# A change to a kernel

A Trainium2 kernel in raw Bass. Each change is traced through the code before it is run; then its result is given, and at the end why.

## The inputs

From the reference program:

~~~python
kernel_name = 'mk_xattn_ffn_d1_seqx_r2_444e0b'
~~~

The reference program's inputs, by name, type and shape:

~~~text
x: float32 [4, 2048, 512]
ctx_512: float32 [4, 77, 256]
L0_xattn_Wq: float32 [512, 512]
L0_xattn_bq: float32 [512]
L0_xattn_Wk: float32 [256, 512]
L0_xattn_bk: float32 [512]
L0_xattn_Wv: float32 [256, 512]
L0_xattn_bv: float32 [512]
L0_xattn_Wo: float32 [512, 512]
L0_xattn_bo: float32 [512]
L0_ffn_gate_w: float32 [8, 512]
L0_ffn_expert_w: float32 [8, 512, 512]
~~~

## The kernel

This version passes the check below. Parts that the changes do not touch are left out, as marked.

~~~python
import math
from contextlib import ExitStack
import concourse.bass as bass
from concourse import mybir
F32, F32R, F16, BF16, I32 = (mybir.dt.float32, mybir.dt.float32r, mybir.dt.float16,
                             mybir.dt.bfloat16, mybir.dt.int32)
ALU = mybir.AluOpType
ACT = mybir.ActivationFunctionType
X = mybir.AxisListType.X
P = 128
B, LQ, DM = 4, 2048, 512
LK, DC = 77, 256
H = 16
DK = DM // H
E = 8
EPS = 1e-5
KT = DM // P
CT = DC // P
HG = P // DK
TPC = 4
CH = TPC * P
# ... lines 22 to 25 left out
VR = 96
VC = DK + 1
NTOK = B * LQ
REGION = NTOK + P
# ... lines 30 to 40 left out
STEPS = order("""
# ... lines 42 to 48 left out
SCALAR = order("""
    T0 T1 C0 T2 C1 T3 S00 S01 C2 Q0 S02 S03 C3 S10 S11 Q1 S12 S13 EX0 S20 S21 S22 S23 Q2 X0 S30 S31 Q3 S32 X1 X2 S33 X3
""")
GPSIMD = order("""
# ... lines 53 to 78 stand in the diff
    S32 X1 X2 S33 X3 EX3
""")
GPSIMD_ZERO = order("""
    P02 P03 P12 P13 F P22 P23 P32 P33 A0 A1 A2 A3
# ... lines 83 to 102 left out
SCALAR_END = order("""
    C0 C1 C2 C3 E30 E31 E32 E33 E40 E41 E42 E43 E50 E51 E52 E53 E60 E61 E62 E63 E70 E71 E72 E73
""")
# ... lines 106 to 112 stand in the diff
    return [s for s in table if (s[0] in FRONT and front) or (s[0] in CORE and core) or (s[0] in TAIL and tail)
            or (s[0] in NEXT and new) or (s[0] in SUMS and sums)]
assert VECTOR.index(("GC",)) < VECTOR.index(("GX",))
assert STEPS[-1] == ("M", KT - 1, TPC - 1)
# ... lines 117 to 124 left out
class Chunk:
    def __init__(self, b, c):
        self.b, self.c = b, c
    def plus(self, k):
        return Chunk(self.b, self.c + k)
    @property
    def static(self):
        return isinstance(self.b, int)
    @property
    def n(self):
        return self.b * CPB + self.c
    @property
    def slot(self):
        return self.c % CPB
    @property
    def batch(self):
        return self.b + self.c // CPB
    def is_(self, k):
        return self.static and self.n == k
    def steps(self, table=STEPS):
        i = self.n if self.static else 1
        if i >= NCHUNK - 1 and id(table) in ENDINGS:
            return ENDINGS[id(table)][i - NCHUNK + 1]
        if i < 1:
            return STARTS[id(table)][i + 1]
        return steps_of(i < NCHUNK - 1, i < NCHUNK, True, i < NCHUNK - 2, table, not self.static)
    def number(self, what, kinds):
        own = [s for s in self.steps() if s[0] in kinds]
        first, second, full = (len([s for s in t if s[0] in kinds])
                               for t in (STEPS_FIRST, STEPS_ZERO, steps_of(True, True, True)))
        k = own.index(what)
        if self.is_(-1):
            return k
        if self.is_(0):
            return first + k
        if self.is_(NCHUNK):
            before = len([s for s in STEPS_LAST if s[0] in kinds])
            return first + second + full * (NCHUNK - 2) + before + k
        return (self.n - 1) * full + (first + second + k)
def build(nc, x, ctx, Wq, bq, Wk, bk, Wv, bv, Wo, bo, gate_w, expert_w, out):
    es = ExitStack()
    sems = {}
    def sb(name, shape, dt=F32, stack=es):
        return stack.enter_context(nc.sbuf_tensor(name, shape, dt))
    def sem(name):
        if name not in sems:
            sems[name] = es.enter_context(nc.semaphore(name))
        return sems[name]
    def wait_alone(eng, name, value):
        eng.wait_ge(sem(name), value)
        eng.sem_inc(sem("waited_alone"))
    def steps(eng, name):
        n = [0]
        def do(ins):
            n[0] += 1
            ins.then_inc(sem(name), 1)
            eng.wait_ge(sem(name), n[0])
        return do
# ... lines 183 to 185 left out
    ident = sb("ident", [P, P])
    base = sb("base", [P, E])
# ... lines 188 to 195 left out
    pows = sb("pows", [P, 2, TPC])
# ... lines 197 to 199 left out
    slot = sb("slot", [P, 2, TPC], I32)
# ... lines 201 to 204 left out
    gt = [sa(f"gate_{s}", [P, KT, E], F16) for s in ("hi", "lo")]
    wg = [sa(f"wogate_{s}", [P, KT, E], F16) for s in ("hi", "lo")]
    k_nat = [sa(f"k_nat_{s}", [P, KT, B + 1, LK], F16) for s in ("hi", "lo")]
    k_next = sa("k_next", [P, H, LK], F16)
    k_now = sa("k_now", [P, H, LK], F16)
    k_cur = sa("k_cur", [P, KT, HG * LK], F16)
    v_now = [sa(f"v_now_{s}", [VR, H, VC], F16) for s in ("hi", "lo")]
    v_all = [sa(f"v_all_{s}", [VR, B, H, VC], F16) for s in ("hi", "lo")]
# ... lines 213 to 221 left out
    token = sa("token", [P, TPC])
    bst = sa("bst", [P, TPC, 6])
    mv = sa("mv", [P, TPC, 2])
    ve = sa("ve", [P, TPC])
    rstd = sa("rstd", [P, TPC])
    std = sa("std", [P, 2, TPC])
# ... lines 228 to 240 left out
    SLOT = 2 * KT * DM * 2
    def at(name, shape, dt, where, more=0):
# ... lines 243 to 245 left out
    xt = [slot_at(f"xt_{c}", [P, TPC, DM], F32, k) for c, k in ((0, 1), (1, 2), (2, 0))]
    xt.append(at("xt_3", [P, TPC, DM], F32, "xt3"))
    xn = slot_at("xn", [P, TPC, DM], F32, 3)
    xnT = [slot_at(f"xnT_{s}", [P, KT, CH], F16, 4, n * SLOT // 2) for n, s in enumerate(("hi", "lo"))]
# ... lines 250 to 261 left out
    def scatter(m, pool):
        par = m.slot % 2
        wait_alone(pool, "slot_ready", m.n + 1)
        wait_alone(pool, "pay_stats", m.n + 2)
        for t in range(TPC):
# ... lines 267 to 277 stand in the diff
            ins = tt.tensor_copy(k_cur[j * DK:(j + 1) * DK, :, j * LK:(j + 1) * LK], src)
        ins.then_inc(sem("k_built"), 1)
    def stack_k(tt, b):
        wait_alone(tt, "keys_in", 16 * 3 * HG * b)
        tt.tensor_copy(k_now[0:3 * DK, :, :], k_next[0:3 * DK, :, :]).then_inc(sem("stack_built"), 1)
    def copy_v(b):
        for dst, src in zip(v_now, v_all):
# ... lines 285 to 288 left out
    def load_rows(sp, t, u):
        first = sp.value_load(tab[0:1, 0, bass.ds(t, 1)], min_val=0, max_val=E * REGION)
        sp.dma_start(row[:, u, :], rows[bass.ds(first, P), :]).then_inc(sem(f"row_in{u}"), 16)
    with ExitStack() as st:
        q_st = at("q_st", [P, H, CH], F16, "q_st")
        nmT = at("nmT", [H, CH], F16, "nmT")
        pf = at("pf", [LK, HG, CH], F32, "pf")
        pp = [at(f"p_{s}", [VR, 2, HG, CH], F16, "pp", n * 8192) for n, s in enumerate(("hi", "lo"))]
        cc = at("cc", [P, TPC, DM], F32, "cc")
        cT = [at(f"cT_{s}", [P, KT, CH], F16, "cT", n * 4096) for n, s in enumerate(("hi", "lo"))]
# ... lines 299 to 313 left out
        which = late("which", [P, NTILE])
# ... lines 315 to 318 left out
        sbank = [st.enter_context(nc.psum_tensor(f"scoresT{c}", [P, 512], F32)) for c in range(SB)]
        obank = [st.enter_context(nc.psum_tensor(f"pv{c}", [P, 512], F32)) for c in range(2)]
        wbank = [st.enter_context(nc.psum_tensor(f"work{c}", [P, 512], F32)) for c in range(WB)]
# ... lines 322 to 324 left out
        raw_q = at("raw_q", [P, KT, DM], F32, "cc")
        raw_o = at("raw_o", [P, KT, DM], F32, "xt3")
        woT = at("woT", [P, KT, DM], F32, "cT")
        cx = at("cx", [LK, B, DC], F32, "pf")
        raw_k = at("raw_k", [P, CT, DM], F32, "pf", 4096)
        kf = at("kf", [P, KT, B, LK], F32, "q_st")
        raw_v = spare("raw_v", [P, CT, DM], F32, 0)
        cxT = spare("cxT", [P, CT, B, LK], F32, 4096)
# ... lines 333 to 339 left out
        bvec = spare("bvec", [P, 4, KT], F32, 15584)
        BQ, BK, BO, BV = range(4)
        mq = spare("mq", [P, KT + 1], F32, 15648)
        ma = spare("ma", [P, 2], F32, 15680)
        mo = spare("mo", [P, KT], F32, 15712)
        mb = spare("mb", [P, 4], F32, 15744)
# ... lines 346 to 350 left out
        zero = spare("zero", [P, 1], F32, 15936)
# ... lines 352 to 364 left out
        def use(i, *what):
            return i.number(what, BANKED)
# ... lines 367 to 399 left out
        def _(sp):
            def load(dst, src, name):
                sp.dma_start(dst, src).then_inc(sem(name), 16)
            def prologue():
                load(cx[:], ctx.rearrange("b s d -> s b d"), "ld_cx")
                load(raw_k[:], Wk.rearrange("(t p) n -> p t n", p=P), "ld_wk")
                for t in range(TPC):
                    load(xt[0][:, t, :], x[0, t * P:(t + 1) * P, :], "x_in0" if t == TPC - 1 else f"x_first{t}")
                for k in range(KT):
                    load(raw_q[:, k, :], Wq[k * P:(k + 1) * P, :], f"ld_wq{k}")
                load(raw_v[:], Wv.rearrange("(t p) n -> p t n", p=P), "ld_wv")
                load(raw_o[:], Wo.rearrange("(t p) n -> p t n", p=P), "ld_wo")
                load(xt[1][:], xv[1], "x_in1")
                load(bo_rep[:], bo.rearrange("(a n) -> a n", a=1).to_broadcast([P, DM]), "ld_bo_rep")
                with nc.allow_non_contiguous_dma(reason="two bias vectors by feature"):
                    load(bvec[:, BV, :], bv.rearrange("(t p) -> p t", p=P), "ld_bias")
                    load(bvec[:, BO, :], bo.rearrange("(t p) -> p t", p=P), "ld_bias")
                load(xt[2][:], xv[2], "x_in2")
# ... lines 418 to 425 stand in the diff
                sp.dma_start(ebuf[par][:], piece(i.n + 1)).then_inc(sem(f"e_pre{par}"), 16)
            def iteration(i):
                if not i.is_(-1) and not i.is_(NCHUNK):
# ... lines 429 to 434 stand in the diff
                    sp.dma_start(xt[n.slot][:],
                                 xv[bass.ds(n.n, 1), :, :, :].rearrange("a p t d -> p (a t) d"))\
                        .then_inc(sem(f"x_in{n.slot}"), 16)
                if i.slot == 0 and 0 <= (i.n if i.static else 1) < NCHUNK:
                    wait_alone(sp, "stack_built", i.batch + 1)
                    load_keys(sp, i.batch + 1, k_next, "keys_in")
                if not i.static:
# ... lines 442 to 458 stand in the diff
                    for half in range(2):
                        sp.wait_ge(sem(f"q_stacked{half}"), 16 * 3 * HG * NCHUNK)
                    for e in range(E - 1):
                        sp.dma_start(er[e][:], expert_w[e].rearrange("(t p) h -> p t h", p=P))\
# ... lines 463 to 465 left out
            sp.wait_ge(sem("keys_in"), 16 * 3 * HG * B)
            sp.wait_ge(sem("table_ready"), 1)
            sp.wait_ge(sem("padded"), 16 * (E + 1))
            for par in range(2):
                sp.wait_ge(sem(f"scattered{par}"), 16 * TPC * (NCHUNK // 2) + 16)
# ... lines 471 to 473 left out
        def _(pool):
            own = OwnCount(4)
            def do(ins):
                own.done += 1
                ins.then_inc(sem("pool_step"), 1)
                wait_alone(pool, "pool_step", own.value())
            def ln(n):
# ... lines 481 to 490 stand in the diff
                if i.is_(0) and t == 0:
                    pool.wait_ge(sem("work_used"), use(i, "DB") + 1)
                nc.gpsimd.tensor_tensor(xt[i.slot][:, t, :], xt[i.slot][:, t, :], bo_rep[:], ALU.add)\
                    .then_inc(sem("x_plus_bo"), 1)
            def prologue():
                do = steps(pool, "pool_prep")
                do(nc.gpsimd.memset(ident[:], 0.0))
                nc.gpsimd.affine_select(out=ident[:], in_=ident[:], compare_op=ALU.not_equal, fill=1.0, base=0,
                                        pattern=[[-1, P]], channel_multiplier=1).then_inc(sem("ident_ready"), 1)
                nc.gpsimd.memset(ones[:], 1.0).then_inc(sem("ones_ready"), 1)
                nc.gpsimd.memset(pows[:, 0, :], -0.5)
                do(nc.gpsimd.memset(pows[:, 1, :], 0.5))
# ... lines 503 to 511 stand in the diff
                nc.gpsimd.tensor_copy(tri[:], onesf[:])
                nc.gpsimd.iota(base[:], pattern=[[REGION, E]], base=0, channel_multiplier=0,
# ... lines 514 to 528 stand in the diff
                        x_plus_bo(i, *at)
                    elif kind == "P":
                        p_lo(nc.gpsimd, pool, i, *at).then_inc(sem("p_lo_pool"), 1)
                        if at == [KT - 1, HG - 1] and i.slot == CPB - 1 and not i.is_(NCHUNK - 1):
# ... lines 533 to 545 left out
            wait_alone(pool, "scores_ready", H * NCHUNK)
            do = steps(pool, "pool_experts")
            do(nc.gpsimd.iota(region[:], pattern=[[REGION, E]], base=0, channel_multiplier=0,
                              allow_small_or_imprecise_dtypes=True))
            do(nc.gpsimd.iota(row_p[:], pattern=[[0, 1]], base=0, channel_multiplier=1,
                              allow_small_or_imprecise_dtypes=True))
            do(nc.gpsimd.iota(tile[:], pattern=[[1, NTILE]], base=0, channel_multiplier=0,
                              allow_small_or_imprecise_dtypes=True))
# ... lines 554 to 569 left out
        def _(pe):
            HL = ((0, 0), (1, 0), (0, 1))
            def sum_of(dst, pairs):
                for n, (a, b_) in enumerate(pairs):
                    ins = nc.tensor.matmul(dst, a, b_, start=n == 0, stop=n == len(pairs) - 1)
                return ins
            def value_heads(b):
                if b == 0:
                    pe.wait_ge(sem("ld_wv"), 16)
                if b == 1:
                    pe.wait_ge(sem("gT_ready"), 1)
                if b == 3:
# ... lines 582 to 605 stand in the diff
                    nc.tensor.transpose(scale_bank[0:2, 0:P], ma[:], ident[:]).then_inc(sem("a_turned"), 1)
                if kind == "AB":
                    pe.wait_ge(sem("ones_ready"), 1)
                    pe.wait_ge(sem("diag_a"), 1)
                    nc.tensor.matmul(scale_bank[:, P:P + 2], ones[0:2, :], diag_a[:], start=True, stop=True)\
                        .then_inc(sem("a_spread"), 1)
                if kind == "BT":
                    pe.wait_ge(sem("mb_ready"), 1)
                    pe.wait_ge(sem("scale_a"), 1)
                    nc.tensor.transpose(scale_bank[0:4, 0:P], mb[:], ident[:]).then_inc(sem("b_turned"), 1)
                if kind == "BB":
# ... lines 617 to 622 stand in the diff
                return ins
            def used(i, *what):
                pe.wait_ge(sem("work_used"), use(i, *what) + 1)
            def transposed(ps, src):
# ... lines 627 to 629 left out
            def scores(i, g, j):
                n = g * HG + j
                if i.is_(0) and n == 0:
                    pe.wait_ge(sem("v_split"), B)
                    pe.wait_ge(sem("keys_first"), 16 * 3 * HG)
                    pe.wait_ge(sem("k_now_clear"), 1)
                if n == 0:
                    pe.wait_ge(sem("max_stacked"), 16 * (i.n + 1))
                if j == 0 and g % 2 == 0:
                    pe.wait_ge(sem(f"q_stacked{g // 2}"), 16 * 3 * HG * (i.n + 1))
                pe.wait_ge(sem("exp_done"), H * i.n + n + 1)
# ... lines 641 to 643 left out
                    .then_inc(sem("scores_ready"), 1)
# ... lines 645 to 661 left out
            def banked(i, kind, *at):
                k = use(i, kind, *at)
                if i.is_(-1) and k < WB:
                    pe.wait_ge(sem("k_drained"), k + 1)
                else:
                    pe.wait_ge(sem("work_used"), k - WB + 1)
# ... lines 668 to 684 left out
                if kind == "M":
                    g, t = at
                    if t == 0:
                        pe.wait_ge(sem("hi_ready"), i.number(("Q", g), SPLIT) + 1)
                        pe.wait_ge(sem("k_built"), i.plus(1).batch + 1)
                    return nc.tensor.matmul(ps[:, 0:HG * LK], q[0][:, g, t * P:(t + 1) * P], k_cur[:, g, :],
                                            start=True, stop=True)
                if kind == "E":
# ... lines 693 to 695 left out
                    for f in range(KT):
                        ins = nc.tensor.transpose(ps[:, f * P:(f + 1) * P], er[e][:, f, k * P:(k + 1) * P], ident[:])
                    return ins
                if kind == "NM":
                    used(i.plus(-1), "M", KT - 1, TPC - 1)
# ... lines 701 to 711 stand in the diff
                                          [v[:, k, :] for v in w], k == 0, k == KT - 1)
                    return ins
                if kind == "DW":
# ... lines 715 to 755 left out
            def iteration(i):
                for kind, *at in i.steps():
                    if kind == "S":
# ... lines 759 to 772 stand in the diff
            def prologue():
                with nc.allow_non_contiguous_dma(reason="two bias vectors by feature"):
# ... lines 775 to 796 stand in the diff
                act.wait_ge(sem("scale_a"), 1)
                scaled(wq[0][:, :, g * P:(g + 1) * P], raw_q[:, :, g * P:(g + 1) * P], S_WQ).then_inc(sem("wq_hi"), 1)
            def key_hi():
                act.wait_ge(sem("scale_a"), 1)
                act.wait_ge(sem("k_nat_clear"), 1)
                scaled(k_nat[0][:, :, 0:B, :], kf[:], S_K).then_inc(sem("k_hi"), 1)
            def value_hi(b):
                act.wait_ge(sem("scale_b"), 1)
                act.wait_ge(sem("v_clear"), 1)
# ... lines 806 to 808 left out
            def output_weight(k):
                act.wait_ge(sem("scale_b"), 1)
                scaled(wo[0][:, k, :], raw_o[:, k, :], S_WO).then_inc(sem("wo_hi"), 1)
            def bias_columns():
                act.wait_ge(sem("ld_bias"), 2 * 16)
                nc.scalar.activation(bmat[:], bvec[:, BO:BV + 1, :].unsqueeze(3).to_broadcast([P, 2, KT, P]),
                                     ACT.Copy).then_inc(sem("bmat_ready"), 1)
            act.nop().then_inc(sem("exp_done"), SB)
            def normalised_x(n, t):
                if t == 0:
                    act.wait_ge(sem("factors_ready"), n.n + 1)
                nc.scalar.activation(xn[:, t, :], xt[n.slot][:, t, :], ACT.Identity, scale=rstd[:, t:t + 1],
                                     bias=nmr[:, t:t + 1]).then_inc(sem("xn_ready"), 1)
            def sum_piece(i, k):
                par = sum_par(i, k)
                src = ebuf[par][:]
                if i.is_(0) and k >= 2:
                    act.wait_ge(sem(f"e_in{E - 1}"), 16)
                    src = er_pre[:, 2 * par:2 * par + 2, :]
                else:
                    loads = 1 if i.is_(0) else i.b * (CPB // 2) + (i.c + 1) // 2 + 1
                    act.wait_ge(sem(f"e_pre{par}"), 16 * loads)
                if not i.is_(0) or k >= 2:
# ... lines 832 to 838 stand in the diff
                        first[kind](*at)
                    elif kind == "EX":
                        sum_piece(i, *at)
                    elif kind == "X":
                        act.wait_ge(sem("work_filled"), use(i, "T", *at) + 1)
                        normalised_x(i.plus(2), *at)
                    elif kind in SPLIT:
                        act.wait_ge(sem("work_filled"), use(i, kind, *at) + 1)
                        ps = bank_of(i, kind, *at)
                        if kind == "E":
                            e, k = at
                            if (e, k) == (0, 0):
                                act.wait_ge(sem("e_scale"), 1)
                                act.wait_ge(sem("work_used"), use(i, "O", TPC - 1) + 1)
                            ins = nc.scalar.activation(e_w[:, e, 0, k, :], ps[:, :], ACT.Identity,
                                                       scale=scl[:, S_E:S_E + 1])
                        elif kind == "DG":
                            flat = ps[:, 0:KT * E]
                            nc.scalar.activation(wgf[:].rearrange("p k e -> p (k e)"), flat, ACT.Copy)
                            ins = scaled(wg[0][:].rearrange("p k e -> p (k e)"), flat, S_WG)
                        elif kind == "Q":
                            ins = nc.scalar.activation(q[0][:, at[0], :], ps[:, :], ACT.Identity,
                                                       bias=bq_s[:, at[0]:at[0] + 1])
                        else:
                            dst = (xnT if kind == "T" else cT)[0][:, :, at[0] * P:(at[0] + 1) * P]
# ... lines 864 to 875 left out
                        act.wait_ge(sem("scores_ready"), H * i.n + n + 1)
# ... lines 877 to 882 left out
        def _(dve):
# ... lines 884 to 887 left out
            def do(ins):
                mark(ins)
                dve.wait_ge(sem("dve_step"), own.value())
            dve.nop().then_inc(sem("stack_built"), 1)
            dve.nop().then_inc(sem("normalised"), 2)
            dve.nop().then_inc(sem("values_ready"), 4)
            dve.nop().then_inc(sem("pay_stats"), 1)
            dve.nop().then_inc(sem("p_lo_ready"), HG)
            dve.nop().then_inc(sem("p_lo_pool"), HG)
            def ln_stats(n, t):
                if t == 0:
                    dve.wait_ge(sem(f"x_in{n.slot}"), 16 * (n.batch + 1))
                ins = nc.vector.bn_stats(bst[:, t, :], xt[n.slot][:, t, :])
                if t == TPC - 1:
                    mark(ins)
# ... lines 903 to 909 stand in the diff
                nc.vector.tensor_scalar(ve[:], mv[:, :, 1], EPS, None, ALU.add).then_inc(sem("ln_stats"), 1)
            def lo(i, kind, *what):
                dve.wait_ge(sem("hi_ready"), i.number((kind, *what), SPLIT) + 1)
                ps = bank_of(i, kind, *what)
                if kind == "DG":
                    low(wg[1][:].rearrange("p k e -> p (k e)"), ps[:, 0:KT * E], scl[:, S_WG:S_WG + 1],
                        wg[0][:].rearrange("p k e -> p (k e)")).then_inc(sem("work_used"), 1)
                    return
                at, *more = what
                if kind == "E":
                    k, = more
                    nc.vector.scalar_tensor_tensor(out=e_w[:, at, 1, k, :], in0=ps[:, :], scalar=scl[:, S_E:S_E + 1],
                                                   in1=e_w[:, at, 0, k, :], op0=ALU.mult, op1=ALU.subtract)\
                        .then_inc(sem("work_used"), 1)
# ... lines 924 to 928 left out
                else:
                    dst = [v[:, :, at * P:(at + 1) * P] for v in (xnT if kind == "T" else cT)]
                    ins = nc.vector.tensor_tensor(dst[1], ps[:, :].rearrange("p (k n) -> p k n", k=KT), dst[0],
                                                  ALU.subtract)
                ins.then_inc(sem("work_used"), 1)
# ... lines 934 to 943 left out
            def banked(i, kind, *at):
                dve.wait_ge(sem("work_filled"), use(i, kind, *at) + 1)
# ... lines 946 to 957 left out
                if kind == "DB":
                    dve.wait_ge(sem("ld_bo_rep"), 16)
# ... lines 960 to 970 stand in the diff
                                                          in1=gate_c[:].unsqueeze(1).to_broadcast([P, TPC, E]),
                                                          op0=ALU.mult, op1=ALU.add)
                m = i.plus(-1)
# ... lines 974 to 1004 left out
                dve.wait_ge(sem("work_used"), use(i, "R") + 1)
# ... lines 1006 to 1031 left out
                dve.wait_ge(sem("work_used"), use(i, "GC") + 1)
# ... lines 1033 to 1039 left out
                dve.wait_ge(sem("work_used"), use(i, "O", t) + 1)
# ... lines 1041 to 1050 left out
            def slots(i):
                par = i.plus(-1).slot % 2
                dve.wait_ge(sem("work_used"), use(i, "R") + 1)
# ... lines 1054 to 1057 left out
                nc.vector.tensor_scalar(token[:], token[:], float(CH), None, ALU.add).then_inc(sem("slot_ready"), 1)
            XY = mybir.AxisListType.XY
            early = steps(dve, "dve_prep")
            def absmax(dst, src, axis=XY):
                return nc.vector.tensor_reduce(dst, src, axis, ALU.max, apply_absolute_value=True)
            def clear(half):
                return nc.vector.memset(half[:], 0.0)
# ... lines 1065 to 1111 stand in the diff
                nc.vector.tensor_scalar(diag[:], ident[0:n, 0:n], top[:], None, ALU.mult).then_inc(sem(name), 1)
            def powers(c, src):
                early(nc.vector.tensor_scalar(bound[:, c], src, 1e-25, None, ALU.max))
                early(nc.vector.tensor_scalar(inv[:, c].bitcast(I32), bound[:, c].bitcast(I32), 0x7F800000, None,
                                              ALU.bitwise_and))
            def a_reduced():
                dve.wait_ge(sem("a_turned"), 1)
                reduced(top_a, scale_bank[0:2, 0:P], diag_a, "diag_a")
            def a_scales():
# ... lines 1121 to 1131 left out
            def query_weight(g):
# ... lines 1133 to 1136 left out
            def key_lo():
# ... lines 1138 to 1140 left out
                    .then_inc(sem("k_lo"), 1)
            def output_max(k):
# ... lines 1143 to 1147 left out
            def b_maxima():
# ... lines 1149 to 1173 left out
            def value_lo(b):
                dve.wait_ge(sem("v_hi"), b + 1)
                low(v_all[1][0:LK, b, :, 0:DK], v_bank[b][0:LK, :].rearrange("p (h k) -> p h k", h=H),
                    scl[0:LK, S_V:S_V + 1], v_all[0][0:LK, b, :, 0:DK]).then_inc(sem("v_split"), 1)
            def first_values():
                dve.wait_ge(sem("v_split"), B)
                copy_v(0)
            def output_weight(k):
                dve.wait_ge(sem("wo_hi"), k + 1)
                low(wo[1][:, k, :], raw_o[:, k, :], scl[:, S_WO:S_WO + 1], wo[0][:, k, :]).then_inc(sem("wo_lo"), 1)
            def gate_sums():
                n = 0
                dve.wait_ge(sem("work_used"), use(Chunk(0, 0), "DK") + 1)
                early(nc.vector.scalar_tensor_tensor(out=gx[:, n], in0=gx[:, n], scalar=inv[:, S_G:S_G + 1],
                                                     in1=gate_c[:].unsqueeze(1).to_broadcast([P, TPC, E]),
                                                     op0=ALU.mult, op1=ALU.add))
            def piece_max(i, k):
# ... lines 1191 to 1197 stand in the diff
                "P": lambda i, g, j: p_lo(nc.vector, dve, i, g, j).then_inc(sem("p_lo_ready"), 1), "V": normalise, "B": ln2_stats, "VE": ln2_end, "H": one_hot, "SL": slots,
                "PD": pad_rows, "TA": tiles_of_experts, "TB": table,
                "L": lambda i, t: ln_stats(i.plus(2), t), "LE": lambda i: ln_end(i.plus(2)),
            }
            def iteration(i):
                own.begin(i)
                for kind, *at in i.steps(VECTOR):
# ... lines 1205 to 1210 left out
                    elif kind in BANKED:
                        banked(i, kind, *at).then_inc(sem("work_used"), 1)
                    elif kind == "K":
                        if i.slot == CPB - 1 and not i.is_(NCHUNK - 1):
                            dve.wait_ge(sem("work_used"), use(i.plus(-1), "M", KT - 1, TPC - 1) + 1)
                            build_k(nc.vector, i.plus(1).batch)
                    else:
# ... lines 1218 to 1224 stand in the diff
        xn2 = at("xn2", [P, U, DM], F32, "q_st", 16384)
        x2T = [at(f"x2T_{s}", [P, 2, KT, P], F16, "pf", n * 2048) for n, s in enumerate(("hi", "lo"))]
        res = at("res", [P, U, DM], F32, "pp")
# ... lines 1228 to 1342 left out
~~~

## The check

Each version is built for the chip and then run in the instruction-level simulator with its race detector on. The run must end, and the outputs must be finite and agree with the reference within bounds. A version can fail by a data race, a semaphore race, a deadlock, NaN or inf, wrong values, a read of memory that it has not written, or a refusal by the build. The simulator fills memory that was never written with NaN and refuses most reads of bytes that still belong to an earlier tile.

## Change 1, to the kernel above

~~~diff
--- before.py
+++ after.py
@@ -53,26 +53,28 @@
     A0 A1 A2 P02 P03 A3 P12 P13 F P22 P23 P32 P33 G D
 """)
 STEPS_FIRST = order("""
-    T0 T1 AT T2 T3 AB DV1 Q0 DV2 Q1 M00 M01 M02 M03 BT Q2 M10 M11 M12 M13 BB Q3 M20 M21 M22 M23 DV3 GX M30 M31 M32 M33
+    CX0 CX1 K0 K1 K2 K3 CG DV0 T0 T1 AT T2 T3 AB DV1 Q0 DV2 Q1 M00 M01 M02 M03 BT Q2 M10 M11 M12 M13 BB Q3 M20 M21 M22
+    M23 DV3 M30 M31 M32 M33
 """)
 VECTOR_FIRST = order("""
-    T0 T1 AR T2 T3 AS WQ0 WQ1 WQ2 WQ3 KL Q0 OM0 OM1 OM2 OM3 BM L0 Q1 M00 M01 M02 M03 BR L1 Q2 M10 M11 M12 M13 BS GS L2 L3
-    Q3 M20 M21 M22 M23 LE GX DV0 M30 M31 M32 M33 DV1 DV2 DV3 CV
+    Z VC1 KZ CB ST0 ST1 ST2 ST3 SA GM CM BQ MK MQ0 MQ1 MQ2 MQ3 MA GT VC0 T0 T1 AR T2 T3 AS WQ0 WQ1 WQ2 WQ3 KL Q0 OM0
+    OM1 OM2 OM3 BM L0 Q1 M00 M01 M02 M03 BR L1 Q2 M10 M11 M12 M13 BS GS L2 L3 Q3 M20 M21 M22 M23 LE DV0 M30 M31 M32
+    M33 DV1 DV2 DV3 CV
 """)
 SCALAR_FIRST = order("""
-    T0 T1 T2 T3 WQ0 KH WQ1 WQ2 WQ3 Q0 Q1 Q2 DV0 Q3 DV1 DV2 DV3 X0 X1 X2 X3
+    PZ0 CA PZ1 KE0 KE1 KE2 KE3 XN0 XN1 XN2 XN3 T0 T1 T2 T3 WQ0 KH WQ1 WQ2 WQ3 Q0 Q1 Q2 DV0 Q3 DV1 DV2 DV3 X0 X1 X2 X3
 """)
 GPSIMD_FIRST = order("""
-    KC F
+    LN VO KC KD TR F
 """)
 STEPS_ZERO = order("""
-    NM S00 S01 T0 T1 S02 S03 T2 T3 S10 Q0 S11 M00 S12 M01 DW0 DW1 Q1 PV0 S13 M02 DW2 DW3 M03 M10 S20 S21 M11 M12 DT
+    NM GY S00 S01 T0 T1 S02 S03 T2 T3 S10 Q0 S11 M00 S12 M01 DW0 DW1 Q1 PV0 S13 M02 DW2 DW3 M03 M10 S20 S21 M11 M12 DT
     M13 S22 S23 Q2 DG S30 S31 PV1 M20 Q3 S32 M21 DB S33 M22 PV2 M23 DK M30 GX PV3 M31 M32 M33
 """)
 VECTOR_ZERO = order("""
-    NM T0 T1 P00 P01 T2 T3 WO0 Q0 WO1 M00 M01 DW0 DW1 L0 L1 P10 P11 Q1 M02 WO2 DW2 DW3 M03 L2 M10 EM0 M11 L3 M12 LE
-    P20 P21 V00 V01 DT M13 EM1 WO3 Q2 DG V10 V11 M20 P30 Q3 EM2 V20 M21 DB M22 M23 V21 P31 DK GB M30 GX V30 M31 M32 EM3
-    M33 V31
+    NM GY T0 T1 P00 P01 T2 T3 WO0 Q0 WO1 M00 M01 DW0 DW1 L0 L1 P10 P11 Q1 M02 WO2 DW2 DW3 M03 L2 M10 EM0 M11 L3 M12 LE
+    P20 P21 V00 V01 DT M13 EM1 WO3 Q2 DG V10 V11 M20 P30 Q3 EM2 V20 M21 DB M22 M23 V21 P31 DK GB M30 GX V30 M31 M32
+    EM3 M33 V31
 """)
 SCALAR_ZERO = order("""
     S00 S01 T0 T1 S02 S03 T2 T3 WO0 S10 S11 Q0 WO1 S12 S13 Q1 WO2 EX0 S20 S21 WO3 S22 S23 Q2 EX1 DG X0 BV S30 S31 Q3 EX2
@@ -106,7 +108,7 @@
 FRONT, CORE, TAIL = {"T", "Q", "M", "GX"}, {"NM", "S", "PV", "P", "V", "K", "A"}, {"C", "O", "GC", "R", "B", "H", "VE", "SL", "G", "D"}
 NEXT = {"X", "L", "LE", "F"}
 SUMS = {"EX", "EM"}
-BANKED = {"T", "C", "NM", "Q", "M", "O", "GX", "GC", "R", "E", "DW", "DT", "DG", "DB", "DK"}
+BANKED = {"T", "C", "NM", "Q", "M", "O", "GX", "GC", "R", "E", "DW", "DT", "DG", "DB", "DK", "GY"}
 SPLIT = {"T", "C", "Q", "E", "DG"}
 WB, SB = 4, 2
 def steps_of(front, core, tail, new=False, table=STEPS, sums=False):
@@ -267,11 +269,12 @@
             nc.gpsimd.indirect_dma_start(
                 out=rows, out_offset=bass.IndirectOffsetOnAxis(ap=slot[:, par, t:t + 1], axis=0),
                 in_=pay[:, par, t, :], in_offset=None).then_inc(sem(f"scattered{par}"), 16)
-    def load_keys(sp, b, dst, name):
-        for part, half in ((0, 0), (1, 0), (2, 1)):
+    def load_keys(eng, b, dst, name, parts=range(3)):
+        for part in parts:
+            half = part // 2
             for j in range(HG):
                 src = k_nat[half][j * DK:(j + 1) * DK, :, bass.ds(b, 1), :].rearrange("p g a s -> p (g a) s")
-                sp.dma_start(dst[part * DK:(part + 1) * DK, j:H:HG, :], src).then_inc(sem(name), 16)
+                eng.dma_start(dst[part * DK:(part + 1) * DK, j:H:HG, :], src).then_inc(sem(name), 16)
     def build_k(tt, b):
         for j in range(HG):
             src = k_nat[0][j * DK:(j + 1) * DK, :, bass.ds(b, 1), :].rearrange("p g a s -> p (g a) s")
@@ -418,8 +421,22 @@
                 for k in range(2):
                     load(ebuf[k][:], piece(k), f"e_pre{k}")
                 load(er_pre[:], expert_w[E - 1].rearrange("(t p) h -> p t h", p=P), f"e_in{E - 1}")
-                sp.wait_ge(sem("k_lo"), 1)
-                load_keys(sp, 0, k_now, "keys_first")
+            def stack_queries(i, g):
+                if i.is_(-1) and g >= 2:
+                    return
+                if g % 2 and not i.is_(-1):
+                    wait_alone(sp, "scores_ready", H * i.n + (g + 1) * HG)
+                if g % 2 or i.static:
+                    sp.wait_ge(sem("work_used"), use(i, "Q", g) + 1)
+                if g % 2:
+                    stack_pair(g // 2)
+            def stack_pair(pair):
+                for part, half in ((0, 0), (1, 1), (2, 0)):
+                    for j in range(HG):
+                        sp.dma_start(
+                            q_st[part * DK:(part + 1) * DK, 2 * pair * HG + j:2 * (pair + 1) * HG:HG, :],
+                            q[half][j * DK:(j + 1) * DK, 2 * pair:2 * pair + 2, :])\
+                            .then_inc(sem(f"q_stacked{pair}"), 16)
             def load_piece(i):
                 wait_alone(sp, "e_maxed", sum_number(i, 0) - 1)
                 par = sum_par(i, 0)
@@ -429,6 +446,9 @@
                     sp.wait_ge(sem("work_used"), use(i, "NM") + 1)
                     sp.dma_start(q_st[3 * DK:KR, :, :], nmT[:])\
                         .then_inc(sem("max_stacked"), 16)
+                if i.is_(0):
+                    sp.wait_ge(sem("work_used"), use(i.plus(-1), "Q", KT - 1) + 1)
+                    stack_pair(1)
                 if not i.static or 1 <= i.n <= NCHUNK - 3:
                     n = i.plus(2)
                     wait_alone(sp, "work_used", use(i.plus(-1), "O", TPC - 1) + 1)
@@ -442,17 +462,7 @@
                     load_piece(i)
                 for kind, *at in i.steps():
                     if kind == "Q":
-                        g, = at
-                        if g % 2 and not i.is_(-1):
-                            wait_alone(sp, "scores_ready", H * i.n + (g + 1) * HG)
-                        if g % 2 or i.static:
-                            sp.wait_ge(sem("work_used"), use(i, "Q", g) + 1)
-                        for part, half in ((0, 0), (1, 1), (2, 0)) if g % 2 else ():
-                            for j in range(HG):
-                                sp.dma_start(
-                                    q_st[part * DK:(part + 1) * DK, (g - 1) * HG + j:(g + 1) * HG:HG, :],
-                                    q[half][j * DK:(j + 1) * DK, g - 1:g + 1, :])\
-                                    .then_inc(sem(f"q_stacked{g // 2}"), 16)
+                        stack_queries(i, *at)
                 if i.is_(NCHUNK - 1):
                     sp.wait_ge(sem("work_used"), use(i.plus(-1), "M", KT - 1, TPC - 1) + 1)
                     sp.wait_ge(sem("max_stacked"), 16 * NCHUNK)
@@ -481,10 +491,10 @@
                 wait_alone(pool, "ln_stats", n.n + 1)
                 if not n.is_(0):
                     wait_alone(pool, "xn_ready", TPC * n.n)
-                nc.gpsimd.tensor_tensor(std[:, n.slot % 2, :], ve[:], pows[:, 1, :], ALU.pow)
                 do(nc.gpsimd.tensor_tensor(rstd[:], ve[:], pows[:, 0, :], ALU.pow))
                 do(nc.gpsimd.tensor_tensor(nmr[:], mv[:, :, 0], rstd[:], ALU.mult))
                 nc.gpsimd.tensor_scalar(nmr[:], nmr[:], -1.0, None, ALU.mult).then_inc(sem("factors_ready"), 1)
+                nc.gpsimd.tensor_tensor(std[:, n.slot % 2, :], ve[:], rstd[:], ALU.mult).then_inc(sem("std_ready"), 1)
             def x_plus_bo(i, t):
                 if t == 0:
                     wait_alone(pool, "xn_ready", TPC * (i.n + 1))
@@ -503,9 +513,11 @@
                 do(nc.gpsimd.tensor_tensor(nmr[:], pows[:, 1, :], pows[:, 0, :], ALU.pow))
                 do(nc.gpsimd.memset(k_now[:], ROW_ONE))
                 pool.nop().then_inc(sem("k_now_clear"), 1)
-                ln(Chunk(0, 0))
-                pool.wait_ge(sem("v_zero"), 1)
+            def value_ones():
+                pool.wait_ge(sem("v_zero"), 2)
                 nc.gpsimd.memset(v_all[0][:, :, :, DK], 1.0).then_inc(sem("v_clear"), 1)
+            def rank_tables():
+                do = steps(pool, "pool_tables")
                 do(nc.gpsimd.memset(onesf[:], 1.0))
                 do(nc.gpsimd.affine_select(out=onesf[:], in_=onesf[:], compare_op=ALU.is_gt, fill=0.0, base=0,
                                            pattern=[[1, P]], channel_multiplier=-1))
@@ -514,15 +526,27 @@
                                allow_small_or_imprecise_dtypes=True)
                 nc.gpsimd.iota(weight8[:], pattern=[[-1, E]], base=E, channel_multiplier=0,
                                allow_small_or_imprecise_dtypes=True)
-                do(nc.gpsimd.iota(token[:], pattern=[[P, TPC]], base=0, channel_multiplier=1,
-                                  allow_small_or_imprecise_dtypes=True))
-                pool.nop().then_inc(sem("tables_ready"), 1)
+                nc.gpsimd.iota(token[:], pattern=[[P, TPC]], base=0, channel_multiplier=1,
+                               allow_small_or_imprecise_dtypes=True).then_inc(sem("tables_ready"), 1)
+            def first_stacks():
+                pool.wait_ge(sem("k_now_clear"), 1)
+                load_keys(nc.gpsimd, 0, k_now, "keys_first", range(2))
+                pool.wait_ge(sem("k_lo"), 1)
+                load_keys(nc.gpsimd, 0, k_now, "keys_first", range(2, 3))
             def iteration(i):
                 own.begin(i)
                 for kind, *at in i.steps(GPSIMD):
                     if kind == "KC":
                         pool.wait_ge(sem("k_hi"), 1)
                         build_k(nc.gpsimd, 0)
+                    elif kind == "LN":
+                        ln(Chunk(0, 0))
+                    elif kind == "VO":
+                        value_ones()
+                    elif kind == "TR":
+                        rank_tables()
+                    elif kind == "KD":
+                        first_stacks()
                     elif kind == "F":
                         ln(i.plus(2))
                     elif kind == "A":
@@ -582,24 +606,26 @@
                     pe.wait_ge(sem("scale_b"), 1)
                 sum_of(v_bank[b][0:LK, :], [(cxT[:, k, b, :], raw_v[:, k, :]) for k in range(CT)])\
                     .then_inc(sem("v_filled"), 1)
-            def prologue():
-                pe.wait_ge(sem("ident_ready"), 1)
-                pe.wait_ge(sem("ld_cx"), 16)
-                for k in range(CT):
-                    for b in range(B):
-                        ins = nc.tensor.transpose(sbank[k][:, b * LK:(b + 1) * LK], cx[:, b, k * P:(k + 1) * P],
-                                                  ident[0:LK, 0:LK])
-                    ins.then_inc(sem("cx_filled"), 1)
+            def context(k):
+                if k == 0:
+                    pe.wait_ge(sem("ident_ready"), 1)
+                    pe.wait_ge(sem("ld_cx"), 16)
+                for b in range(B):
+                    ins = nc.tensor.transpose(sbank[k][:, b * LK:(b + 1) * LK], cx[:, b, k * P:(k + 1) * P],
+                                              ident[0:LK, 0:LK])
+                ins.then_inc(sem("cx_filled"), 1)
+            def gate():
                 pe.wait_ge(sem("gate_centred"), 1)
                 for k in range(KT):
                     ins = nc.tensor.transpose(obank[0][:, k * E:(k + 1) * E], g8[:, k * P:(k + 1) * P], ident[0:E, 0:E])
                 ins.then_inc(sem("g_filled"), 1)
-                pe.wait_ge(sem("ld_wk"), 16)
-                pe.wait_ge(sem("cxT0"), 1)
-                pe.wait_ge(sem("cxT1"), 1)
-                for g in range(KT):
-                    sum_of(wbank[g][:, 0:B * LK], [(raw_k[:, k, g * P:(g + 1) * P], cxT[:, k, :, :]) for k in range(CT)])\
-                        .then_inc(sem("k_filled"), 1)
+            def keys(g):
+                if g == 0:
+                    pe.wait_ge(sem("ld_wk"), 16)
+                    pe.wait_ge(sem("cxT0"), 1)
+                    pe.wait_ge(sem("cxT1"), 1)
+                sum_of(wbank[g][:, 0:B * LK], [(raw_k[:, k, g * P:(g + 1) * P], cxT[:, k, :, :]) for k in range(CT)])\
+                    .then_inc(sem("k_filled"), 1)
             def scale_step(kind):
                 if kind == "AT":
                     pe.wait_ge(sem("ma_ready"), 1)
@@ -617,6 +643,7 @@
                     pe.wait_ge(sem("diag_b"), 1)
                     nc.tensor.matmul(scale_bank[:, P:P + 4], ones[0:4, :], diag_b[:], start=True, stop=True)\
                         .then_inc(sem("b_spread"), 1)
+            first = {"CX": context, "CG": gate, "K": keys, "DV": value_heads}
             def product(dst, a, bm, first=True, final=True):
                 for n, (ia, ib) in enumerate(HL):
                     ins = nc.tensor.matmul(dst, a[ia], bm[ib], start=first and n == 0, stop=final and n == 2)
@@ -701,11 +728,12 @@
                     for t in range(TPC):
                         ins = nc.tensor.transpose(ps[0:H, t * P:(t + 1) * P], negmax[:, t, :], ident[:])
                     return ins
-                if kind in ("GX", "GC"):
-                    a, w = (xnT, gt) if kind == "GX" else (cT, wg)
-                    if i.is_(-1):
+                if kind in ("GX", "GY", "GC"):
+                    a, w = (cT, wg) if kind == "GC" else (xnT, gt)
+                    if kind == "GY":
                         pe.wait_ge(sem("gate_split"), 1)
-                    used(i, "T" if kind == "GX" else "C", TPC - 1)
+                    else:
+                        used(i, "T" if kind == "GX" else "C", TPC - 1)
                     for t in range(TPC):
                         for k in range(KT):
                             ins = product(ps[:, t * E:(t + 1) * E], [v[:, k, t * P:(t + 1) * P] for v in a],
@@ -759,14 +787,12 @@
                         scores(i, *at)
                     elif kind == "PV":
                         values(i, *at)
-                    elif kind == "DV":
-                        value_heads(*at)
+                    elif kind in first:
+                        first[kind](*at)
                     elif kind in ("AT", "AB", "BT", "BB"):
                         scale_step(kind)
                     else:
                         banked(i, kind, *at).then_inc(sem("work_filled"), 1)
-            prologue()
-            value_heads(0)
             iterations(pe, iteration)
         @blk.scalar
         def _(act):
@@ -775,22 +801,22 @@
                     act.dma_start(bvec[:, BK, :], bk.rearrange("(t p) -> p t", p=P)).then_inc(sem("ld_bk"), 16)
                     act.dma_start(bvec[:, BQ, :], bq.rearrange("(t p) -> p t", p=P)).then_inc(sem("ld_bq"), 16)
                 act.dma_start(g8[:], gate_w).then_inc(sem("ld_gate"), 16)
+            def clear(n):
                 act.wait_ge(sem("zero_ready"), 1)
-                def clear(p_):
-                    flat = p_[:].rearrange("p a j s -> p (a j s)").bitcast(F32)
-                    nc.scalar.activation(flat, zero[0:VR, :].to_broadcast([VR, HG * CH]), ACT.Copy)
-                clear(pp[0])
+                flat = pp[n][:].rearrange("p a j s -> p (a j s)").bitcast(F32)
+                nc.scalar.activation(flat, zero[0:VR, :].to_broadcast([VR, HG * CH]), ACT.Copy)
+            def context():
                 act.wait_ge(sem("cx_filled"), 1)
                 nc.scalar.activation(cxT[:, 0, :, :], sbank[0][:, 0:B * LK].rearrange("p (b s) -> p b s", b=B), ACT.Copy)\
                     .then_inc(sem("cxT0"), 1)
-                clear(pp[1])
-                act.wait_ge(sem("ld_bk"), 16)
-                for g in range(KT):
-                    act.wait_ge(sem("k_filled"), g + 1)
-                    nc.scalar.activation(kf[:, g, :, :], wbank[g][:, 0:B * LK].rearrange("p (b s) -> p b s", b=B),
-                                         ACT.Identity, bias=bvec[:, BK, g:g + 1]).then_inc(sem("k_drained"), 1)
-                for t in range(TPC):
-                    normalised_x(Chunk(0, 0), t)
+            def keys(g):
+                if g == 0:
+                    act.wait_ge(sem("ld_bk"), 16)
+                act.wait_ge(sem("k_filled"), g + 1)
+                nc.scalar.activation(kf[:, g, :, :], wbank[g][:, 0:B * LK].rearrange("p (b s) -> p b s", b=B),
+                                     ACT.Identity, bias=bvec[:, BK, g:g + 1]).then_inc(sem("k_drained"), 1)
+            def first_rows(t):
+                normalised_x(Chunk(0, 0), t)
             def scaled(dst, src, col):
                 return nc.scalar.activation(dst, src, ACT.Identity, scale=scl[0:src.shape[0], col:col + 1])
             def query_weight(g):
@@ -832,7 +858,7 @@
                     act.wait_ge(sem("e_maxed"), sum_number(i, k) - 1)
                 nc.scalar.activation(ebuf[par][:], src, ACT.Abs, accum_out=e_sum[:, par:par + 1])\
                     .then_inc(sem("e_summed"), 1)
-            first = {"WQ": query_weight, "KH": key_hi, "DV": value_hi, "WO": output_weight, "BV": bias_columns}
+            first = {"PZ": clear, "CA": context, "KE": keys, "XN": first_rows, "WQ": query_weight, "KH": key_hi, "DV": value_hi, "WO": output_weight, "BV": bias_columns}
             def iteration(i):
                 for kind, *at in i.steps(SCALAR):
                     if kind in first:
@@ -903,7 +929,7 @@
             def ln_end(n):
                 wait_alone(dve, "dve_step", own.value())
                 if not n.is_(0):
-                    wait_alone(dve, "factors_ready", n.n)
+                    wait_alone(dve, "std_ready", n.n)
                 for t in range(TPC):
                     ins = nc.vector.bn_aggr(mv[:, t, :], bst[:, t, :])
                 do(ins)
@@ -960,11 +986,12 @@
                     return nc.vector.tensor_tensor(bo_rep[:], ps[:, :], bo_rep[:], ALU.add)
                 if kind == "DK":
                     return nc.vector.tensor_copy(gate_c[:], ps[:, 0:E])
-                if kind == "GX":
-                    n = i.plus(1).slot
+                if kind in ("GX", "GY"):
+                    n = i.slot if kind == "GY" else i.plus(1).slot
+                    dve.wait_ge(sem("std_ready"), 1 if kind == "GY" else i.n + 2)
                     ins = nc.vector.tensor_tensor(gx[:, n % 2], by_tile(ps), std[:, n % 2, :].unsqueeze(2)
                                                   .to_broadcast([P, TPC, E]), ALU.mult)
-                    if i.is_(-1):
+                    if kind == "GY":
                         return ins
                     do(ins)
                     return nc.vector.scalar_tensor_tensor(out=gx[:, n % 2], in0=gx[:, n % 2], scalar=inv[:, S_G:S_G + 1],
@@ -1065,47 +1092,56 @@
             def low(dst, src, scale, hi):
                 return nc.vector.scalar_tensor_tensor(out=dst, in0=src, scalar=scale, in1=hi, op0=ALU.mult,
                                                       op1=ALU.subtract)
-            def prologue():
+            def clear_small():
                 nc.vector.memset(zero[:], 0.0).then_inc(sem("zero_ready"), 1)
                 early(nc.vector.memset(mb[:], 0.0))
                 early(nc.vector.memset(mx_e[:], 0.0))
-                clear(v_all[1])
+            def clear_values(n):
+                nc.vector.memset(v_all[n][:], 0.0).then_inc(sem("v_zero"), 1)
+            def clear_keys():
                 nc.vector.memset(k_cur[:], 0.0)
                 for half in k_nat:
                     ins = nc.vector.memset(half[:, :, B, :], 0.0)
                 ins.then_inc(sem("k_nat_clear"), 1)
+            def context():
+                dve.wait_ge(sem("cx_filled"), 2)
+                nc.vector.tensor_copy(cxT[:, 1, :, :], sbank[1][:, 0:B * LK].rearrange("p (b s) -> p b s", b=B))\
+                    .then_inc(sem("cxT1"), 1)
+            def gate_mean():
                 dve.wait_ge(sem("ld_gate"), 16)
                 early(nc.vector.tensor_reduce(gmean[:], g8[:], X, ALU.add))
                 early(nc.vector.tensor_scalar(gmean[:], gmean[:], 1.0 / DM, None, ALU.mult))
                 nc.vector.tensor_scalar(g8[:], g8[:], gmean[:, 0:1], None, ALU.subtract).then_inc(sem("gate_centred"), 1)
-                dve.wait_ge(sem("cx_filled"), 2)
-                nc.vector.tensor_copy(cxT[:, 1, :, :], sbank[1][:, 0:B * LK].rearrange("p (b s) -> p b s", b=B))\
-                    .then_inc(sem("cxT1"), 1)
-                dve.wait_ge(sem("ld_cx"), 16)
-                absmax(mb[0:LK, 0:1], cx[:])
-                dve.wait_ge(sem("ld_bq"), 16)
-                early(absmax(mq[:, KT:KT + 1], bvec[:, BQ, :], X))
-                early(nc.vector.tensor_scalar(mq[:, KT:KT + 1], mq[:, KT:KT + 1], 1.0 / DM, None, ALU.mult))
+            def gate_copy():
                 dve.wait_ge(sem("g_filled"), 1)
                 nc.vector.tensor_copy(gT[:].rearrange("p k e -> p (k e)"), obank[0][:, 0:KT * E])\
                     .then_inc(sem("gT_ready"), 1)
-                n = Chunk(0, 0)
-                for t in range(TPC):
-                    dve.wait_ge(sem("x_in0" if t == TPC - 1 else f"x_first{t}"), 16)
-                    ins = nc.vector.bn_stats(bst[:, t, :], xt[0][:, t, :])
-                early(ins)
+            def context_max():
+                dve.wait_ge(sem("ld_cx"), 16)
+                absmax(mb[0:LK, 0:1], cx[:])
+            def bias_max():
+                dve.wait_ge(sem("ld_bq"), 16)
+                early(absmax(mq[:, KT:KT + 1], bvec[:, BQ, :], X))
+                nc.vector.tensor_scalar(mq[:, KT:KT + 1], mq[:, KT:KT + 1], 1.0 / DM, None, ALU.mult)
+            def first_stats(t):
+                dve.wait_ge(sem("x_in0" if t == TPC - 1 else f"x_first{t}"), 16)
+                ins = nc.vector.bn_stats(bst[:, t, :], xt[0][:, t, :])
+                if t == TPC - 1:
+                    early(ins)
+            def first_stats_end():
                 for t in range(TPC):
                     ins = nc.vector.bn_aggr(mv[:, t, :], bst[:, t, :])
                 early(ins)
                 nc.vector.tensor_scalar(ve[:], mv[:, :, 1], EPS, None, ALU.add).then_inc(sem("ln_stats"), 1)
-                clear(v_all[0]).then_inc(sem("v_zero"), 1)
-                for k in range(KT):
-                    dve.wait_ge(sem(f"ld_wq{k}"), 16)
-                    ins = absmax(mq[:, k:k + 1], raw_q[:, k, :], X)
-                early(ins)
-                nc.vector.tensor_reduce(ma[:, 1:2], mq[:], X, ALU.max)
+            def query_max(k):
+                dve.wait_ge(sem(f"ld_wq{k}"), 16)
+                absmax(mq[:, k:k + 1], raw_q[:, k, :], X)
+            def key_max():
                 dve.wait_ge(sem("k_drained"), KT)
-                absmax(ma[:, 0:1], kf[:].rearrange("p g b s -> p (g b s)"), X).then_inc(sem("ma_ready"), 1)
+                absmax(ma[:, 0:1], kf[:].rearrange("p g b s -> p (g b s)"), X)
+            def a_maxima():
+                early(nc.vector.nop())
+                nc.vector.tensor_reduce(ma[:, 1:2], mq[:], X, ALU.max).then_inc(sem("ma_ready"), 1)
             def reduced(top, ps, diag, name):
                 early(nc.vector.tensor_reduce(top[:], ps, X, ALU.max))
                 n = top.shape[0]
@@ -1191,7 +1227,9 @@
                 par = sum_par(i, k)
                 dve.wait_ge(sem("e_summed"), sum_number(i, k) + 1)
                 nc.vector.tensor_tensor(mx_e[:], mx_e[:], e_sum[:, par:par + 1], ALU.max).then_inc(sem("e_maxed"), 1)
-            first = {"AR": a_reduced, "AS": a_scales, "WQ": query_weight, "KL": key_lo, "OM": output_max, "BM": b_maxima,
+            first = {"Z": clear_small, "CB": context, "VC": clear_values, "KZ": clear_keys, "GM": gate_mean, "GT": gate_copy,
+                     "CM": context_max, "BQ": bias_max, "ST": first_stats, "SA": first_stats_end, "MQ": query_max,
+                     "MK": key_max, "MA": a_maxima, "AR": a_reduced, "AS": a_scales, "WQ": query_weight, "KL": key_lo, "OM": output_max, "BM": b_maxima,
                      "BR": b_reduced, "BS": b_scales, "GS": gate_split, "DV": value_lo, "CV": first_values,
                      "WO": output_weight, "GB": gate_sums}
             own_parts = {
@@ -1218,7 +1256,6 @@
                         own_parts[kind](i, *at)
                         if (kind, *at) == ("V", KT - 1, 1) and i.slot == CPB - 1 and not i.is_(NCHUNK - 1):
                             copy_v(i.plus(1).batch)
-            prologue()
             iterations(dve, iteration)
     U = UNROLL
     with ExitStack() as st:
~~~

### Trace

1. The hunks, in order.
 - Tables: STEPS_FIRST gains CX, K, CG and DV0 and loses GX. VECTOR_FIRST, SCALAR_FIRST and GPSIMD_FIRST take the prologue pieces. STEPS_ZERO and VECTOR_ZERO gain GY.
 - BANKED gains GY.
 - `load_keys` gains an engine and `parts`.
 - SP: the `k_lo` wait and first key load leave; `stack_queries`/`stack_pair` arrive. Pair 1 of chunk -1 moves into iteration 0.
 - Pool: `std` becomes `ve*rstd` after `nmr`, with new semaphore `std_ready`. The ones in `v_all`, rank tables and first key stacks become steps, with new semaphore `pool_tables`.
 - PE: the prologue becomes `context`, `gate` and `keys`; GY takes `xnT` and `gt`.
 - ACT: the prologue becomes PZ, CA, KE and XN.
 - DVE: `ln_end` waits `std_ready`; GX/GY wait `std_ready`. The prologue is cut into pieces, and `early(nc.vector.nop())` stands in `a_maxima`.

2. Bank numbers. BANKED in STEPS_FIRST is T×4, Q×4, M×16 = 24, formerly 25. STEPS_ZERO gains one, so first+second is unchanged and later chunks keep their numbers. At chunk 0, NM is 24 and GY is 25. The DVE order in FIRST is T0 T1 T2 T3 Q0 Q1 M00..M03 Q2 M10..M13 Q3 M20..M23 M30..M33, the PE order. In ZERO both run NM GY T0..T3 Q0 M00 M01 DW0 DW1 Q1 M02 DW2 DW3 M03 M10 M11 M12 DT M13 Q2 DG M20 Q3 M21 DB M22 M23 DK M30 GX M31 M32 M33. The counts agree.

3. GY operands. It skips `used(T)`. NM just before it waits `used(i.plus(-1), "M", KT - 1, TPC - 1)`, that is work_used >= 24, past every T of chunk -1. `gt` is covered by `gate_split`. Can T0 of chunk 0 overwrite `xnT` under GY? ACT waits `work_filled` for T0, which PE issues after GY, and the Trainium skill's TensorE page states that matmuls complete in program order. Closed.

4. `std`. Chunk n gives `std_ready` n+1. GY waits 1 for chunk 0; GX at i waits `i.n + 2` for chunk i+1. Is slot 0 rewritten early? `ln(2)` waits `ln_stats` 3, from LE of iteration 0, behind GY on DVE. `ve` and `mv` are protected: `wait_alone(dve, "std_ready", n.n)` falls after pool's last read. `rstd` is complete through `do` before `std` reads it. `gx[:,0]` is written by GY before GB, and GB waits work_used past DK. Closed.

5. OwnCount(4) on pool. LN does two `do` calls and F two, four before iteration 0, formerly two in the prologue and two in iteration -1. `begin` is left out, so its treatment of iteration -1 cannot be checked.

6. First trips for deadlock. DVE Z raises zero_ready, so ACT PZ0 runs. PE CX0/CX1 need `ident` and `ld_cx`; ACT CA and DVE CB fill `cxT`. PE K0..K3 follow, ACT KE0..KE3 drain them, and DVE MK gets k_drained 4. SA raises ln_stats, pool LN raises factors_ready, and ACT XN feeds T0. DVE GM precedes PE CG; GT precedes PE DV1. MA precedes PE AT. VC1 and VC0 give v_zero 2 for VO, and VC0 waits on nothing from pool. KC waits k_hi and KD waits k_lo; by then LN has given DVE LE its `std_ready` 1. No cycle appears in the printed lines.

7. Keys. `half = part // 2` gives 0,0,1, matching the old pairs. KD waits k_now_clear, KC's earlier wait covers k_hi, then k_lo is waited before part 2. The increments are 3×4×16 = 192, and PE waits `16 * 3 * HG` = 192. SP no longer waits k_lo, yet loads batch 1 from `k_nat` at iteration 0. Is that ordered? Its NM wait needs work_used 25, which DVE raises well after KL in its queue. KL's output is therefore complete, with the DVE queue strict FIFO. Closed.

8. Query stacks. Pair 0 gives heads j and 4+j; pair 1 gives 8+j and 12+j, as before. Pair 1 waits Q3's work_used before reading `q`. S20 waits `q_stacked1` before PE issues Q2 of chunk 0, so `q[:,2:4]` is not overwritten under the DMA. Closed.

9. Values and tables. Both `clear_values` raise v_zero, and VO waits 2 before writing ones. ACT's `value_hi` waits v_clear. In `rank_tables` the final iota raises tables_ready; each Q7 core works in order and completion joins all eight, so the earlier iotas are covered.

10. Maxima. Formerly the last `absmax(mq[:, k:k + 1], ...)` went through `early(ins)`: the writer itself raised `dve_prep`, and DVE waited for it before `tensor_reduce(ma[:, 1:2], mq[:], X, ALU.max)`. Now `query_max` carries no increment. MQ3 writes `mq[:, 3:4]`, and the next DVE items are `early(nc.vector.nop())` and the reduce that reads `mq[:, 0:5]`. Does the nop's increment show that MQ3 has landed?

11. The Trainium skill's PSUM page says a nop is executed by the sequencer, which waits only for prior instructions to be dispatched; its increment can fire while they are in flight. The VectorE page says the pipeline flush does not make a same-engine read-after-write safe: a semaphore or one intervening operation removes the stale read, and a nop is not a datapath operation. So the wait on `dve_prep` can pass with MQ3 still running, and nothing else stands between MQ3's write and the read. The final `tensor_scalar` of BQ, into `mq[:, KT]`, also lost its `early`, though MK and MQ0..MQ3 lie between.

12. Does another wait cover it? MQ3's `ld_wq3` precedes the write, and `ma_ready` follows the read. Neither closes it. The printed nops at `k_now_clear` and the old `tables_ready` each follow a `do` that had already awaited the real writer, so they lend no support. A detector that takes a nop as an in-order engine instruction would accept the pair; that is the remaining uncertainty.

13. Weighing. GY, `std`, the key stacks and the query stacks close on printed lines. OwnCount stays unseen. The fault met first is the MQ3-to-MA read of `mq`, ordered only by a nop's increment, early in iteration -1. The forecast is a data race on `mq` in SBUF, with a pass possible if the nop's increment is modelled as following completion.

Verdict before the run: it fails with a data race (chance of passing: 42 in 100).

### Result

The version failed with a data race.

~~~text
RaceCondition: Single-core race (core 0)
READ(mq_109) without proper synchronization with prior op WRITE(mq_109) which is DVE instruction #23, but this READ is only synchronized with DVE instructions through #22.
Prior Instruction I-8472 : DVE TensorScalarPtr wait:S[dve_prep]>=7 out=[dt.float32@mq_109_set+4:[[5, 128], [1, 1]]] in=[dt.float32@mq_109_set+4:[[5, 128], [1, 1]], 0.001953125] op0=AluOpType.mult reverse0=False op1=AluOpType.bypass reverse1=False apply_transpose=False is_tensor_scalar_addr=False is_scalar_tensor_tensor=False is_tensor_tensor_scan=False negate_second_output=False 
Current Instruction I-8485 : DVE TensorReduce wait:S[dve_prep]>=8 out=[dt.float32@ma_110_set+1:[[2, 128], [1, 1]]] in=[dt.float32@mq_109_set:[[5, 128], [1, 5]]] op=AluOpType.max axis=AxisListType.X  update:S[ma_ready]++1
~~~

## Trying a fix

Steps 10 and 11 found it: I-8485 is MA's reduce, whose `dve_prep` wait for 8 counts only the nop. Value 7 came from BQ's `absmax`, #22; BQ's scaling, #23 (I-8472), stays uncovered, as do MQ0..MQ3. The last `mq` writer, MQ3, must raise 8.

~~~diff
--- before.py
+++ after.py
@@ -1136,10 +1136,11 @@
             def query_max(k):
                 dve.wait_ge(sem(f"ld_wq{k}"), 16)
-                absmax(mq[:, k:k + 1], raw_q[:, k, :], X)
+                ins = absmax(mq[:, k:k + 1], raw_q[:, k, :], X)
+                if k == KT - 1:
+                    early(ins)
             def key_max():
                 dve.wait_ge(sem("k_drained"), KT)
                 absmax(ma[:, 0:1], kf[:].rearrange("p g b s -> p (g b s)"), X)
             def a_maxima():
-                early(nc.vector.nop())
                 nc.vector.tensor_reduce(ma[:, 1:2], mq[:], X, ALU.max).then_inc(sem("ma_ready"), 1)
             def reduced(top, ps, diag, name):
~~~

MQ3 is the last of the `mq` writers in VECTOR_FIRST, so its completion increment, awaited before MA, covers BQ's scaling and all four maxima. One increment replaces another, so later `dve_prep` counts keep their values. `ma_ready` still follows MK in queue order. The remaining risk is a fault the early stop hid: the unseen `OwnCount.begin` around LN in iteration -1, or a bank or query-stack order later on. The printed lines for those close. Chance of passing: 77 in 100.

The patched version failed with a data race.

~~~text
RaceCondition: Serialization hazard (Pool instruction with Q7 core 2 reading SBUF partitions 32-47 then Pool instruction with Q7 core 0 reading SBUF partitions 32-47): the earlier instruction is Pool instruction #18 and engine Pool is only synchronized with Pool instructions through #17 when the current instruction issues; two Q7 cores both reading, or both writing, the same 16 SBUF partitions at the same time can corrupt data and hang the Pool engine (seen on trn2 hardware). Make the Pool engine wait for the earlier instruction's completion before it issues the current one.
Earlier instruction:
I-775 :  PL TensorTensor out=[dt.float32@std_set:[[8, 128], [1, 4]]] in=[dt.float32@ve_set:[[4, 128], [1, 4]], dt.float32@rstd_set:[[4, 128], [1, 4]]] op=AluOpType.mult  update:S[std_ready]++1
Current instruction:
[cut]
~~~

### A second try, on top of the first

The first fault is gone; its patch held, and a fault it hid now shows. Pool #18, I-775, is LN's `std` multiply over 128 partitions, so core 2 reads 32-47. The current instruction is cut; by the code it is likely KC's `build_k` copy for j = 1, whose operand starts at partition DK = 32, giving those rows to core 0. Its `k_hi` wait reaches Pool only through `factors_ready`, #17. The old rank tables' `do` calls stood between; moving them behind KC set it off. VO's memset and `k_cur` clash likewise, and so do `build_k` and TR's memset, since `k_lo` does not follow `k_built`. Pool must await completion on both sides of KC: `v_clear`, raised after `std`, covers both earlier instructions, and `k_built` the copies.

~~~diff
--- before.py
+++ after.py
@@ -517,4 +517,5 @@
                 pool.wait_ge(sem("v_zero"), 2)
                 nc.gpsimd.memset(v_all[0][:, :, :, DK], 1.0).then_inc(sem("v_clear"), 1)
+                pool.wait_ge(sem("v_clear"), 1)
             def rank_tables():
                 do = steps(pool, "pool_tables")
@@ -540,4 +541,5 @@
                         pool.wait_ge(sem("k_hi"), 1)
                         build_k(nc.gpsimd, 0)
+                        pool.wait_ge(sem("k_built"), 1)
                     elif kind == "LN":
                         ln(Chunk(0, 0))
~~~

Both waits count Pool's own earlier increments, so neither can deadlock, and each covers every Pool compute instruction before it. DVE's later `k_built` increment follows PE's wait on the first, so the added wait for 1 has no semaphore race. All other printed Pool operands near KC start at partition 0. What remains is the unseen `OwnCount.begin` with LN in iteration -1, and faults in later chunks that the early stop still hides. Chance of passing: 77 in 100.

The patched version passed the check.

The run confirms that the version meets the bounds with no race reported, in the simulator; it was not run on a chip. The patch cures both faults and keeps the change. No run tested either Pool wait alone, and since the message's current instruction is cut, KC's copy as the second reader stays an inference from the code. The second try names only the move of the rank tables as what set the fault off. The reported pair also needed the move of `std` to the end of `ln`: in its old place before `do(nc.gpsimd.tensor_tensor(rstd[:], ve[:], pows[:, 0, :], ALU.pow))` the awaited `pool_step` would have covered it. That `k_lo` does not follow `k_built` rests on lines of `key_lo` that are left out. The `k_built` wait also holds back KD; placed before TR it would have served. "All other printed Pool operands near KC start at partition 0" holds for compute only: KD's `load_keys` slices start elsewhere.

## Why change 1 failed

The rule is in the PSUM page of the Trainium skill: a nop's increment can fire while earlier engine instructions are in flight. Before the change, `early` on BQ's `tensor_scalar` and `early(ins)` on the last query `absmax` put the increments on the writers.

The second fault has its own rule: two Q7 cores may not both read, or both write, the same 16 partitions at once, and consecutive Pool instructions are no barrier between cores. Operands with different start partitions can give the same rows to different cores. Where both instructions read such rows, or both write them, completion has to be awaited between them.

A chip is exposed (not run). The VectorE page says one intervening DVE op removes such a stale read, so the reported pair, with MK and MQ0 to MQ3 between, is likely safe there; MQ3's write has only a sequencer nop before its read. The Pool hazard is real on trn2.

The trace in hindsight. Steps 10 and 11 decided the first fault: the nop's increment does not prove that the `mq` writes have landed.

Step 13 is false in "The fault met first is the MQ3-to-MA read of `mq`". The reported write is BQ's `tensor_scalar`, the pair that step 11 passed over with "though MK and MQ0..MQ3 lie between". Those five instructions carry no awaited increment, so for the checker they close nothing. The result settles step 12's doubt.

Step 13 is false too where it says that `std` closes on printed lines. Step 4 checked the order of its bytes, but no step asked which Q7 core serves which partitions in LN, VO, KC and TR, and the run after the first try stopped there. Step 5 rested on left-out `OwnCount` lines; the patched version keeps the printed use of it and passes in the simulator.

To carry over. When a change takes increments off the writers of a buffer and puts one on a trailing `nop`, list every unsignalled write back to the last awaited engine increment, since the checker here reported the oldest of them. When it reorders Pool compute steps, also compare the start partitions of the instructions that no awaited completion separates, even where they share no buffer or are not adjacent. Look for such a completion between any two that start at different partitions and both read, or both write, a common group of 16 partitions through different cores.
